# A change to a kernel

A Trainium2 kernel in Tile. Each change is traced through the code before it is run; then its result is given, and at the end why.

## The inputs

From the reference program:

~~~python
kernel_name = 'mk_gnn_preln_d1_gnn_r8_c1a144'
def setup_inputs(seed: int=0):
    np.random.seed(seed)
    _w = jnp.asarray
    def _rec_inputs():
        import jax
        import jax.numpy as jnp
        _gk = jax.random.key(seed)
        x = -0.0005121 + 1.001 * jax.random.normal(jax.random.fold_in(_gk, 1), (12500, 64), jnp.float32)
        _s = jax.random.randint(jax.random.fold_in(_gk, 2), (200000,), 0, 12500, jnp.int32)
        _d = jax.random.randint(jax.random.fold_in(_gk, 3), (200000,), 0, 12500, jnp.int32)
        _loop = jnp.arange(12500, dtype=jnp.int32)
        src = jnp.concatenate([_s, _d, _loop])
        dst = jnp.concatenate([_d, _s, _loop])
        _o = jnp.argsort(dst, stable=True)
        src = src[_o]
        dst = dst[_o]
        edge_attr_32 = -9.77346e-05 + 0.999888 * jax.random.normal(jax.random.fold_in(_gk, 12), (412500, 32), jnp.float32)
        return (x, src, dst, edge_attr_32)
    x, src, dst, edge_attr_32 = _rec_inputs()
    def _L0_gnn_setup():
        import jax, jax.numpy as jnp
        import numpy as np
        N_NODES = 6250
        N_EDGES = 200000
        NODE_DIM = 64
        EDGE_DIM = 32
        UNITS = 64
        def _glorot(key, shape):
            fan_in, fan_out = (shape[0], shape[1])
            lim = jnp.sqrt(6.0 / (fan_in + fan_out))
            return jax.random.uniform(key, shape, jnp.float32, -lim, lim)
        key = jax.random.key(seed)
        ks = jax.random.split(key, 16)
        msg_in = 2 * NODE_DIM + EDGE_DIM
        upd_in = NODE_DIM + UNITS
        return {'node_features': jax.random.normal(ks[0], (N_NODES, NODE_DIM), jnp.float32), 'edge_features': jax.random.normal(ks[1], (N_EDGES, EDGE_DIM), jnp.float32), 'senders': jax.random.randint(ks[2], (N_EDGES,), 0, N_NODES, jnp.int32), 'receivers': jnp.sort(jax.random.randint(ks[3], (N_EDGES,), 0, N_NODES, jnp.int32)), 'W1': _glorot(ks[4], (msg_in, UNITS)), 'b1': jnp.zeros((UNITS,), jnp.float32), 'W2': _glorot(ks[5], (UNITS, UNITS)), 'b2': jnp.zeros((UNITS,), jnp.float32), 'Wa1': _glorot(ks[6], (msg_in, UNITS)), 'ba1': jnp.zeros((UNITS,), jnp.float32), 'Wa2': _glorot(ks[7], (UNITS, 1)), 'ba2': jnp.zeros((1,), jnp.float32), 'Wu1': _glorot(ks[8], (upd_in, UNITS)), 'bu1': jnp.zeros((UNITS,), jnp.float32), 'Wu2': _glorot(ks[9], (UNITS, UNITS)), 'bu2': jnp.zeros((UNITS,), jnp.float32)}
    _L0_gnn_all = _L0_gnn_setup()
    _L0_gnn_in = {k: v for k, v in _L0_gnn_all.items() if k in ('W1', 'b1', 'W2', 'b2', 'Wa1', 'ba1', 'Wa2', 'ba2', 'Wu1', 'bu1', 'Wu2', 'bu2')}
    del _L0_gnn_all
    return {'x': x, 'src': src, 'dst': dst, 'edge_attr_32': edge_attr_32, 'L0_gnn_W1': _L0_gnn_in['W1'], 'L0_gnn_b1': _L0_gnn_in['b1'], 'L0_gnn_W2': _L0_gnn_in['W2'], 'L0_gnn_b2': _L0_gnn_in['b2'], 'L0_gnn_Wa1': _L0_gnn_in['Wa1'], 'L0_gnn_ba1': _L0_gnn_in['ba1'], 'L0_gnn_Wa2': _L0_gnn_in['Wa2'], 'L0_gnn_ba2': _L0_gnn_in['ba2'], 'L0_gnn_Wu1': _L0_gnn_in['Wu1'], 'L0_gnn_bu1': _L0_gnn_in['bu1'], 'L0_gnn_Wu2': _L0_gnn_in['Wu2'], 'L0_gnn_bu2': _L0_gnn_in['bu2']}
~~~

## The kernel

This version passes the check below. Parts that the changes do not touch are left out, as marked.

~~~python
from contextlib import ExitStack
import concourse.bass as bass
import concourse.tile as tile
from concourse import bass_isa, mybir
from concourse._compat import with_exitstack
from concourse.masks import make_identity
F32 = mybir.dt.float32
I32 = mybir.dt.int32
AF = mybir.ActivationFunctionType
ALU = mybir.AluOpType
AX = mybir.AxisListType
ENG = mybir.EngineType
PSUM = bass.MemoryType.PSUM
DRAM = bass.MemoryType.DRAM
P = 128
EP = 125
D = 64
DE = 32
U = 64
C = 2 * U
S1 = U + 1
K = 8
G = 16
R = 32
SHIFT = 8
W = R + SHIFT
WR = 64
H = K // 2
E2 = H * EP
B = 4
NQ = 4
NC = 8
TABLES = 4
LOTS = ((0, 24), (24, 24), (48, 24), (72, 24), (96, EP - 96))
ROUNDS = 5
SLOTS = {1: ((5, 1), (4, 0), (4, 1), (3, 0), (3, 1)), 4: ((5, 0), (5, 1), (4, 0), (4, 1), (3, 0))}
ROUND = 12582912.0
QUEUES = [(ENG.SP, 8, 0, 16)]
EPS = 1e-5
NEG = -3.0e38
BIG = 3.0e38
PARTS = [("pair", 4 * C), ("we", C), ("bias", C), ("wu2h", 2 * D), ("wa2", U), ("bu2", D), ("w_bu", U),
         ("w2b", U), ("wu1a", U), ("wu2", D), ("ba2", 1)]
HALVED = 4
WHY = "a receiver's number; windows past the last node are padded"
@with_exitstack
def gnn_kernel(ctx: ExitStack, tc: tile.TileContext, n_edges, x, src, src_row, dst, dst_row, first, edge,
               weights, out):
    nc = tc.nc
    NB = x.shape[0] // P
    T = src.shape[1]
    NG = T // K
    NP = NB * P
    CB = 14 if NB % 14 == 0 else 2
    full = n_edges // EP
    const = ctx.enter_context(tc.tile_pool(name="const", bufs=1))
    dram = ctx.enter_context(tc.tile_pool(name="dram", bufs=1, space=DRAM))
    ts_d = dram.tile([NP, C], F32, name="ts_d")
    tr_d = dram.tile([NP + WR, C], F32, name="tr_d")
    hT_d = dram.tile([2 * D, NB // 2, P], F32, name="hT_d")
    bu_d = dram.tile([U, NB, P], F32, name="bu_d")
    NT = -(-NB // NC)
    bq_d = dram.tile([NT, P, P // 2 * NC], F32, name="bq_d")
    xb_d = dram.tile([NT, P, NC * D], F32, name="xb_d")
    ident = const.tile([P, P], F32, name="ident")
    make_identity(nc, ident)
    w_all = const.tile([P, sum(n for _, n in PARTS)], F32, name="w_all")
    part, at = {}, 0
# ... lines 69 to 71 left out
    nh = sum(n for _, n in PARTS[:HALVED])
    w_pair = part["pair"].rearrange("p (r n) -> p r n", r=2)
    wu2h = part["wu2h"].rearrange("p (h d) -> p h d", h=2)
    we, bias, wa2, bu2_r, ba2_c = (part[k] for k in ("we", "bias", "wa2", "bu2", "ba2"))
    w_bu = part["w_bu"][:D + 1]
    w2b = part["w2b"][:S1]
    wu1a, wu2 = part["wu1a"][:U], part["wu2"][:U]
    src_full = const.tile([P, T], I32, name="src_sb")
    src_sb = src_full[:EP]
    base_sb = const.tile([1, NG + 1], I32, name="base_sb")
    iota_w = const.tile([P, 2, W], F32, name="iota_w")
    nc.gpsimd.iota(iota_w, pattern=[[-SHIFT, 2], [1, W]], base=0, channel_multiplier=0,
                   allow_small_or_imprecise_dtypes=True)
    iota_p = const.tile([P, 1], F32, name="iota_p")
    for r in range(0, P, R):
        nc.gpsimd.iota(iota_p[r:r + R], pattern=[[0, 1]], base=0, channel_multiplier=1,
                       allow_small_or_imprecise_dtypes=True)
    real = const.tile([EP, K], F32, name="real")
    nc.vector.memset(real, 1.0)
    nc.gpsimd.affine_select(real, real, pattern=[[-EP, K]], compare_op=ALU.is_ge, fill=0.0,
                            base=n_edges - 1 - (NG - 1) * K * EP, channel_multiplier=-1)
    unreal = const.tile([EP, K], F32, name="unreal")
    nc.vector.tensor_scalar(unreal, real, 1.0, BIG, op0=ALU.subtract, op1=ALU.mult)
    zero = const.tile([P, P], F32, name="zero")
    nc.vector.memset(zero, 0.0)
    dloc = const.tile([EP, T], F32, name="dloc")
    bj = const.tile([P, NG, 2], F32, name="bj")
    hT = const.tile([2 * D, NB // 2, P], F32, name="hT")
    far = const.tile([EP, 3], F32, name="far")
    wrong = const.tile([EP, 1], I32, name="wrong")
    gather = ctx.enter_context(tc.tile_pool(name="gather", bufs=7))
    with tc.tile_pool(name="node1", bufs=1) as node1, \
            tc.tile_pool(name="node", bufs=2) as node, \
            tc.tile_pool(name="node_ps", bufs=2, space=PSUM) as node_ps:
        x_v = x.rearrange("(p b) d -> p b d", b=NB)
        sizes = [8] + [min(CB, NB - 16 - c) for c in range(0, NB - 16, CB)] + [8] if NB > 16 else [NB]
        chunks = [(sum(sizes[:i]), n) for i, n in enumerate(sizes)]
        xcs = []
        for c, n in chunks:
            xc = node.tile([P, CB, D], F32, name="xc", bufs=min(len(chunks), 8))[:, :n, :]
            nc.sync.dma_start(xc, x_v[:, c:c + n, :])
            xcs.append(xc)
            if c == chunks[min(1, len(chunks) - 1)][0]:
                nc.sync.dma_start(w_all[:, :nh], weights[:, :nh])
                nc.sync.dma_start(w_all[:, nh:], weights[:, nh:])
        nc.sync.dma_start(src_full, src)
        nc.sync.dma_start(base_sb[:, :NG], first)
        dst_full = node1.tile([P, T], I32, name="dst_sb")
        nc.sync.dma_start(dst_full, dst)
        dst_sb = dst_full[:EP]
        base_full = node1.tile([P, NG], I32, name="base_p")
        base_p = base_full[:EP]
        nc.sync.dma_start(base_full, bass.AP(tensor=first.tensor, offset=first.offset,
                                             ap=[[0, P], [1, NG]]))
        pin = tc.keep_in_program_order
        def windows():
            pin(nc.vector.tensor_tensor(dloc.rearrange("p (g k) -> p g k", k=K),
                                        dst_sb.rearrange("p (g k) -> p g k", k=K),
                                        base_p[:, :, None].to_broadcast([EP, NG, K]), ALU.subtract))
            last4 = dloc.rearrange("p (g k) -> p g k", k=K)[:, :, H:]
            pin(nc.vector.tensor_scalar(last4, last4, -float(SHIFT), None, op0=ALU.add))
            pin(nc.vector.tensor_tensor(dloc[:, T - K:], dloc[:, T - K:], real, ALU.mult))
            for h in range(2):
                pin(nc.vector.tensor_scalar(bj[:, :, h], base_full, iota_p, float(SHIFT * h),
                                            op0=ALU.add, op1=ALU.add))
            fall = node1.tile([EP, NG - 1], F32, name="fall")
            pin(nc.vector.tensor_tensor(fall, base_p[:, :NG - 1], base_p[:, 1:], ALU.subtract))
            pin(nc.vector.tensor_reduce(far[:, 2:3], fall, AX.X, ALU.max))
        eps = node1.tile([P, 1], F32, name="eps")
        nc.vector.memset(eps, EPS)
        pin(nc.scalar.activation(node1.tile([P, 1], F32, name="spare"), eps, AF.Sqrt))
        xms, sqs, rstds, hs, tss = ({} for _ in range(5))
        def squares(i):
            subtract(i)
            square(i)
        def subtract(i):
            n = chunks[i][1]
            total = node.tile([P, CB], F32, name="total")[:, :n]
            pin(nc.vector.tensor_reduce(total, xcs[i], AX.X, ALU.add))
            xm = xms[i] = node.tile([P, CB, D], F32, name="xm", bufs=3)[:, :n, :]
            pin(nc.vector.scalar_tensor_tensor(xm, total[:, :, None].to_broadcast([P, n, D]), -1.0 / D,
                                               xcs[i], op0=ALU.mult, op1=ALU.add))
        def square(i):
            n = chunks[i][1]
            sq = sqs[i] = node.tile([P, CB, D], F32, name="sq", bufs=3)[:, :n, :]
            pin(nc.scalar.activation(sq, xms[i], AF.Square))
        def totals(i):
            n = chunks[i][1]
            rstd = rstds[i] = node.tile([P, CB], F32, name="rstd")[:, :n]
            pin(nc.vector.tensor_reduce(rstd, sqs.pop(i), AX.X, ALU.add))
        def deviation(i):
            pin(nc.scalar.activation(rstds[i], rstds[i], AF.Sqrt, bias=eps, scale=1.0 / D))
        def normal(i):
            n = chunks[i][1]
            rstd = rstds.pop(i)
            pin(nc.vector.reciprocal(rstd, rstd))
            h = hs[i] = node.tile([P, CB, D], F32, name="h")[:, :n, :]
            pin(nc.vector.scalar_tensor_tensor(h, xms.pop(i), 0.0,
                                               rstd[:, :, None].to_broadcast([P, n, D]),
                                               op0=ALU.max, op1=ALU.mult))
        def transpose(i):
            c, nn = chunks[i]
            h = hs.pop(i)
            pts = []
            for b in range(0, nn, 8):
                n = min(8, nn - b)
                pt = node_ps.tile([P, 4, P], F32, name="pt")
                for k in range(n // 2):
                    pin(nc.tensor.transpose(pt[:, k, :], h[:, b + 2 * k:b + 2 * k + 2, :], ident))
                q = (c + b) // 2
                pin(nc.scalar.copy(hT[:, q:q + n // 2, :], pt[:, :n // 2, :]))
        def senders(i, first, last):
            c, nn = chunks[i]
            last = min(last, nn)
            if first == 0:
                tss[i] = node.tile([P, CB, C], F32, name="ts")[:, :nn, :]
            ts = tss[i]
            for b in range(first, last, 4):
                m = min(4, last - b)
                pn = node_ps.tile([P, 4, C], F32, name="pn", bufs=4)
                for k in range(0, m, 2):
                    pin(nc.tensor.matmul(pn[:, k:k + 2, :], hT[:, (c + b + k) // 2, :],
                                         w_pair[:, 0], start=True, stop=True))
                pin(nc.scalar.copy(ts[:, b:b + m, :], pn[:, :m, :]))
            if last == nn:
                pin(nc.sync.dma_start(
# ... lines 198 to 200 left out
        if nch > 1:
            squares(1)
        pin(nc.vector.tensor_scalar(w_all[:, :nh], w_all[:, :nh], 0.5, None, op0=ALU.mult))
        for i in range(nch + 1):
            if i < nch:
# ... lines 206 to 208 left out
            if i < nch:
                deviation(i)
            if i >= 2 and chunks[i - 2][1] > 8:
                senders(i - 2, 8, CB)
            if i + 2 < nch:
                subtract(i + 2)
            if i >= 1:
                senders(i - 1, 0, 8 if i < nch else CB)
            if i + 2 < nch:
                square(i + 2)
# ... lines 219 to 221 left out
        for c, nn in chunks:
            tr = node.tile([P, CB, C], F32, name="tr")[:, :nn, :]
            for b in range(0, nn, 4):
                n = min(4, nn - b)
                pn = node_ps.tile([P, 4, C], F32, name="pn", bufs=4)
                for i in range(0, n, 2):
                    pin(nc.tensor.matmul(pn[:, i:i + 2, :], hT[:, (c + b + i) // 2, :],
                                         w_pair[:, 1], start=True, stop=True))
                pin(nc.vector.tensor_tensor(tr[:, b:b + n, :], pn[:, :n, :],
                                            bias[:, None, :].to_broadcast([P, n, C]), ALU.add))
            pin(nc.scalar.dma_start(
                tr_d[:NP, :].rearrange("(p b) f -> p b f", b=NB)[:, c:c + nn, :], tr))
# ... lines 234 to 240 left out
def node_bias(tc, b, v, work, ps):
    nc = tc.nc
    NB, w_bu = v["NB"], v["w_bu"]
    n = min(4, NB - b)
    hb = work.tile([D + 1, 4, P], F32, name="hb", bufs=1)
    nc.vector.memset(hb[D:, :, :], 1.0)
    for r in range(2):
        nc.scalar.dma_start(hb[:D, r:n:2, :], v["hT_d"][r * D:(r + 1) * D, b // 2:(b + n) // 2, :])
    pb = ps.tile([P, 4, P], F32, name="mt")
    nc.tensor.matmul(pb[:U, :n, :], w_bu, hb[:, :n, :], start=True, stop=True)
    return pb[:U, :n, :]
def tile_bias(tc, c, first, v, work, ps, bus):
    nc = tc.nc
    m = min(NC, v["NB"] - c)
    if first:
        bus[c] = work.tile([U, P * NC], F32, name="bu", bufs=1)[:, :P * m]
    elif m <= 4:
        return
    i = 0 if first else 4
    n = min(4, m - i)
    pb = node_bias(tc, c + i, v, work, ps).rearrange("u b (h p) -> u h p b", h=2)
    to = bus[c].rearrange("u (h k p b) -> u k h p b", h=2, k=2, b=m // 2)
    for k in range(i // (m // 2), (i + n) // (m // 2)):
        nc.scalar.copy(to[:, k], pb[:, :, :, k * m // 2 - i:(k + 1) * m // 2 - i])
    if i + n == m:
        for h in range(2):
            nc.scalar.dma_start(v["bq_d"][c // NC, h * U:(h + 1) * U, :P // 2 * m],
                              bus[c][:, h * P // 2 * m:(h + 1) * P // 2 * m])
def halves(ap, c, n, k, NB):
    return ap.rearrange("(h p b) d -> p h b d", h=2, b=NB)[:, :, c + k * n // 2:c + (k + 1) * n // 2, :]
def tile_rest(tc, c, v, work):
    nc = tc.nc
    n = min(NC, v["NB"] - c)
    xt = work.tile([P, 4, P], F32, name="hb", bufs=1).rearrange("p a b -> p (a b)")[:, :n * D]
    for k in range(2):
        nc.scalar.dma_start(
            xt[k * P // 2:(k + 1) * P // 2].rearrange("p (h b d) -> p h b d", h=2, d=D),
            halves(v["x"], c, n, k, v["NB"]))
    xv = xt.rearrange("p (b d) -> p b d", d=D)
    nc.vector.tensor_tensor(xv, xv, v["bu2_r"][:, None, :].to_broadcast([P, n, D]), ALU.add)
    nc.scalar.dma_start(v["xb_d"][c // NC, :, :n * D], xt)
def one_pass(tc, n_edges, v):
    nc = tc.nc
    NB, T, NG, NP, NT = (v[k] for k in ("NB", "T", "NG", "NP", "NT"))
    ident, iota_w, bj, dloc, src_sb, base_sb, real, unreal, far, wrong = (
        v[k] for k in ("ident", "iota_w", "bj", "dloc", "src_sb", "base_sb", "real", "unreal",
                       "far", "wrong"))
    ts_d, tr_d, bq_d, xb_d, edge, dst_row = (
        v[k] for k in ("ts_d", "tr_d", "bq_d", "xb_d", "edge", "dst_row"))
    wa2, ba2_c, w2b, wu1a, wu2h, we, gather = (
        v[k] for k in ("wa2", "ba2_c", "w2b", "wu1a", "wu2h", "we", "gather"))
    ACTS, WINS, AHEAD = 8, 3, 2
    starts = list(range(0, NG - 11, B)) + [NG - 11, NG - 9] + list(range(NG - 7, NG))
    NS = len(starts)
    batch = [sum(1 for i in starts if i <= g) - 1 for g in range(NG)]
    size = [e - i for i, e in zip(starts, starts[1:] + [NG])]
    pin = tc.keep_in_program_order
    with ExitStack() as ctx:
        keep = ctx.enter_context(tc.tile_pool(name="keep", bufs=1))
        NH = NP // 2
        sums = keep.tile([P, NH + 2 * W], F32, name="sums")
        stand = keep.tile([P, NH + 2 * W], F32, name="stand")
        bases = keep.tile([33, NG + 1], I32, name="bases")
# ... lines 304 to 308 left out
        nc.vector.tensor_scalar(base_hi[:, :NG], base_sb[:, :NG], float(W - NH), 0.0,
                                op0=ALU.add, op1=ALU.max)
        nmax = keep.tile([P, NS + 1], F32, name="nmax")
        nc.vector.memset(nmax[:, 0:1], BIG)
        scale = keep.tile([P, NS], F32, name="scale")
        total = keep.tile([P, 1], F32, name="total")
        nc.vector.memset(total, 0.0)
        start = keep.tile([P, 2], F32, name="start")
        nc.vector.memset(start[:, 0:1], 0.0)
        nc.vector.memset(start[:, 1:2], BIG)
        ones = keep.tile([P, P], F32, name="ones")
        nc.vector.memset(ones, 1.0)
        inv = keep.tile([P, 1], F32, name="inv")
        eos = [keep.tile([P, NQ * H * P], F32, name=f"eo{i}") for i in range(2)]
        dbs = keep.tile([P, NQ * H * P], F32, name="dbs")
        hT = v["hT"].rearrange("d b p -> d (b p)")
        stack = keep.tile([2 * D, C], F32, name="stack")
        nc.vector.tensor_tensor(stack, v["w_pair"][:, 0, :C], v["w_pair"][:, 0, C:], ALU.add)
        half = keep.tile([P, 1], F32, name="half")
        nc.vector.memset(half[:D], 0.0)
        nc.vector.memset(half[D:], 1.0)
        w2u = keep.tile([S1, 2, U], F32, name="w2u")
        acts = [keep.tile([EP, K, S1], F32, name=f"acts{i}") for i in range(ACTS)]
        for a in acts:
            nc.vector.memset(a[:, :, U:S1], 1.0)
        wins = [keep.tile([P, 2, 2, C], F32, name=f"wins{i}") for i in range(WINS)]
        for w in wins:
            nc.vector.memset(w, 0.0)
            for r in range(2):
                rows = slice(WR + r * DE, WR + (r + 1) * DE)
                nc.vector.tensor_copy(w[rows, :, r, :], we[rows, None, :].to_broadcast([DE, 2, C]))
        with tc.tile_pool(name="work2", bufs=2) as work2, \
                tc.tile_pool(name="small", bufs=3) as small, \
                tc.tile_pool(name="pre_ps", bufs=AHEAD + 1, space=PSUM) as pre_ps, \
                tc.tile_pool(name="one_ps", bufs=1, space=PSUM) as one_ps:
            pes, gss, lgs, ps_, psums, sps, pps, ees, mts, nums, cols, alone = ({} for _ in range(12))
            w2t_ps = one_ps.tile([P, 4, P], F32, name="mt")[:U, 0, :S1]
            nc.tensor.transpose(w2t_ps, w2b, ident[:S1, :S1])
            w2t = small.tile([U, S1], F32, name="w2t", bufs=1)
            nc.vector.tensor_copy(w2t, w2t_ps)
            w2u_ps = one_ps.tile([P, 4, P], F32, name="mt")[:S1, 0, :U]
            nc.tensor.matmul(w2u_ps, w2t, wu1a, start=True, stop=True)
            for h in range(2):
                nc.vector.tensor_copy(w2u[:, h, :], w2u_ps)
            chosen = {g for g in range(8, NG - 12) if g % ROUNDS in SLOTS}
            def numbers(g):
                if g in chosen:
                    e = (g * K + K - 1) * EP
                    n = nums[g] = small.tile([P, EP], I32, name="num", bufs=3)
                    nc.sync.dma_start(n, bass.AP(tensor=v["src_row"].tensor,
                                                 offset=v["src_row"][:, e:].offset, ap=[[0, P], [1, EP]]))
            def places(g):
                if g not in chosen:
                    return
                n = nums[g]
                near = small.tile([1, EP], F32, name="near", bufs=1)
                to = small.tile([1, EP], I32, name="to", bufs=3)
                pin(nc.vector.tensor_scalar(to, n[0:1], 1, None, op0=ALU.logical_shift_right))
                m = NB // 2
                pin(nc.vector.tensor_scalar(near, to, 1.0 / m, 0.5 / m - 0.5, op0=ALU.mult, op1=ALU.add))
                pin(nc.vector.tensor_scalar(near, near, ROUND, None, op0=ALU.add))
                pin(nc.vector.tensor_scalar(near, near, ROUND, float(1 - m * P), op0=ALU.subtract, op1=ALU.mult))
                pin(nc.vector.scalar_tensor_tensor(to, to, float(P), near, op0=ALU.mult, op1=ALU.add))
                pin(nc.vector.tensor_scalar(n, n, 1, None, op0=ALU.bitwise_and))
                cols[g] = small.tile([P, EP], F32, name="cols", bufs=3), to
            def columns(g, first, n):
                if g not in chosen:
                    return
                to, at = cols[g]
                _, regs = nc.values_load_multi_w_load_instructions(
                    at[0:1, first:first + n], engines=[ENG.Activation], min_val=0, max_val=NP // 2 - 1,
                    skip_runtime_bounds_check_because=WHY)
                for i in range(n):
                    pin(nc.scalar.copy(to[:, first + i:first + i + 1], hT[:, bass.ds(regs[i], 1)]))
            def burst(g, k):
                for i in (3, 4, 5):
                    slots = SLOTS.get((g + i) % ROUNDS, ())
                    if (i, k) in slots:
                        columns(g + i, *LOTS[slots.index((i, k))])
            rows_at = {}
            dma = {ENG.SP: nc.sync, ENG.Activation: nc.scalar}
            def single(q, g):
                if g < NG - 4:
                    t = g * K + K - 1 - (g in chosen)
                    rows_at[q, g] = small.tile([1, EP], I32, name=f"one_src{q}", bufs=2)
                    nc.sync.dma_start(rows_at[q, g], v["src_row"][:, t * EP:(t + 1) * EP])
            def rows(q, g):
# ... lines 396 to 402 left out
                if at == 0:
                    rows_at.pop((q, g - every), None)
                    if (q, g) in rows_at:
                        alone[g] = work2.tile([EP, C], F32, name=f"one_gs{q}")
                if at == every // 2:
                    single(q, g + every)
                if (q, g) not in rows_at:
                    return
                a = at * n_rows
# ... lines 412 to 419 left out
                for k in range(n):
                    pin(dma[engine].dma_start(alone[g][a + k:a + k + 1, :], ts_d[bass.ds(regs[k], 1), :]))
            at_sp, at_lo, at_hi, bus = {}, {}, {}, {}
            tr_w = bass.AP(tensor=tr_d.tensor, offset=tr_d.offset,
                           ap=[[C, NP + WR - SHIFT], [SHIFT * C, 2], [1, C]])
            def registers(g, engine, at, base=base_sb, top=NP - 1):
                n = min(NQ, NG + (base is not base_sb) - g)
                _, regs = nc.values_load_multi_w_load_instructions(
                    base[0:1, g:g + n], engines=[engine], min_val=0, max_val=top,
                    skip_runtime_bounds_check_because=WHY)
                for i in range(n):
                    at[g + i] = regs[i]
            def load(g):
                t = g * K
                if g % NQ == 0:
                    registers(g, ENG.SP, at_sp)
                gs = gss[g] = gather.tile([P, K, C], F32, name="gs")[:EP]
                for j in range(K - (g in chosen) - (g in alone)):
                    nc.gpsimd.indirect_dma_start(
                        out=gs[:, j, :], out_offset=None, in_=ts_d[:, :],
                        in_offset=bass.IndirectOffsetOnAxis(ap=src_sb[:, t + j:t + j + 1], axis=0))
                if g % NQ == 0:
                    n = min(NQ, NG - g) * E2
                    eo = eos[g // NQ % 2]
                    i = g // NQ % 2
                    db = dbs[i * WR:(i + 1) * WR].bitcast(I32)
                    for i in range(g, min(g + NQ, NG)):
                        e = slice((i - g) * E2, (i - g + 1) * E2)
                        ees[i] = eo[:, e], db[:, e]
                    nc.sync.dma_start(eo[WR:, :n],
                                      edge[:, g * E2:g * E2 + n])
                    for r in range(2):
                        nc.sync.dma_start(
                            db[r * R:(r + 1) * R, :n],
                            bass.AP(tensor=dst_row.tensor, offset=dst_row[r:r + 1, g * E2:].offset,
                                    ap=[[0, R], [1, n]]))
                eo, db = ees.pop(g)
                win = wins[g % WINS]
                for r in range(2):
                    nc.sync.dma_start(win[r * R:(r + 1) * R, :, r, :],
                                      tr_w[bass.ds(at_sp[g], R), :, :])
                for q in range(len(QUEUES)):
                    if QUEUES[q][0] == ENG.SP:
                        rows(q, g)
                for h in range(2):
                    e = slice(h * E2 // 2, (h + 1) * E2 // 2)
                    pin(nc.vector.tensor_scalar(eo[:WR, e], db[:, e], bj[g // NQ % 2 * WR:(g // NQ % 2 + 1) * WR, g, h:h + 1], None,
                                                op0=ALU.is_equal))
                pe = pes[g] = pre_ps.tile([P, K, C], F32, name="pe")[:EP]
                for q in range(H):
                    pin(nc.tensor.matmul(pe[:, 2 * q:2 * q + 2, :], eo[:, q * EP:(q + 1) * EP],
                                         win[:, q // 2, :, :], start=True,
                                         stop=q < H - 1 or g not in chosen))
                if g in chosen:
                    to, _ = cols[g]
                    pin(nc.vector.scalar_tensor_tensor(to, nums[g], half, to, op0=ALU.is_equal, op1=ALU.mult))
                    pin(nc.tensor.matmul(pe[:, K - 1, :], to, stack, start=False, stop=True))
            def begin(g):
                n = K - (g in chosen) - (g in alone)
                pin(nc.vector.tensor_tensor(gss[g][:, :n, :], pes[g][:, :n, :], gss[g][:, :n, :], ALU.add))
                if g in alone:
                    pin(nc.vector.tensor_tensor(gss[g][:, n, :], pes[g][:, n, :], alone.pop(g), ALU.add))
                if g in chosen:
                    pin(nc.vector.tensor_copy(gss[g][:, K - 1, :], pes[g][:, K - 1, :]))
                pin(nc.scalar.activation(pes[g], gss[g], AF.Tanh))
            def end(g, then=None):
                s = batch[g]
                if g == starts[s]:
                    lgs[s] = small.tile([EP, B * K], F32, name="lg")
                gs, th = gss.pop(g), pes.pop(g)
                def message():
                    pin(nc.vector.scalar_tensor_tensor(acts[g % ACTS][:, :, 0:U], th[:, :, U:C], 1.0,
                                                       gs[:, :, U:C], op0=ALU.add, op1=ALU.mult))
                if g < NG - 1:
                    message()
                att = th[:, :, 0:U]
                pin(nc.vector.scalar_tensor_tensor(att, th[:, :, 0:U], 1.0, gs[:, :, 0:U],
                                                   op0=ALU.add, op1=ALU.mult))
                pin(nc.vector.tensor_tensor(att, att, wa2[:EP, None, :].to_broadcast([EP, K, U]),
                                            ALU.mult))
                k = (g - starts[s]) * K
                pin(nc.vector.tensor_reduce(lgs[s][:, k:k + K], att, AX.X, ALU.add))
                if then:
                    then()
# ... lines 504 to 507 left out
            def top(s):
                n = size[s] * K
                lg = lgs[s]
                pin(nc.vector.tensor_tensor(lg[:, :n], lg[:, :n], ba2_c[:EP].to_broadcast([EP, n]), ALU.add))
                if s == NS - 1:
                    pin(nc.vector.tensor_tensor(lg[:, n - K:n], lg[:, n - K:n], real, ALU.mult))
                    pin(nc.vector.tensor_tensor(lg[:, n - K:n], lg[:, n - K:n], unreal, ALU.add))
                mx = small.tile([EP, 1], F32, name="mx")
                pin(nc.vector.tensor_reduce(mx, lg[:, :n], AX.X, ALU.max))
                mt = one_ps.tile([P, 4, P], F32, name="mt")[:, 0, :EP]
                pin(nc.tensor.transpose(mt, mx.to_broadcast([EP, P]), ident[:EP, :EP]))
                return mt
            def weigh(s):
                n = size[s] * K
                gm = small.tile([P, 1], F32, name="gm")
                pin(nc.vector.tensor_reduce(gm, mts.pop(s), AX.X, ALU.max, negate=True))
                pin(nc.vector.tensor_tensor(nmax[:, s + 1:s + 2], gm, nmax[:, s:s + 1], ALU.min))
                fall = small.tile([P, 1], F32, name="fall")
                pin(nc.vector.tensor_tensor(fall, nmax[:, s + 1:s + 2], nmax[:, s:s + 1], ALU.subtract))
                pin(nc.scalar.activation(scale[:, s:s + 1], fall, AF.Exp))
                p = ps_[s] = small.tile([EP, B * K], F32, name="p")
                psum = small.tile([EP, 1], F32, name="psum")
                pin(nc.scalar.activation(p[:, :n], lgs.pop(s)[:, :n], AF.Exp, bias=nmax[:EP, s + 1:s + 2],
                                         accum_out=psum))
                psums[s] = psum
            def by_node(g):
                k = (g - starts[batch[g]]) * K
                wt = work2.tile([EP, K, W], F32, name="wt")
                p = ps_[batch[g]]
                for j in range(K):
                    pin(nc.vector.tensor_scalar(wt[:, j, :], iota_w[:EP, j // H, :],
                                                dloc[:, g * K + j:g * K + j + 1],
                                                p[:, k + j:k + j + 1],
                                                op0=ALU.is_equal, op1=ALU.mult))
                sp = sps[g] = one_ps.tile([P, 4, P], F32, name="sp")[:S1, 0, :W]
                for j in range(K):
                    pin(nc.tensor.matmul(sp, acts[g % ACTS][:, j, :], wt[:, j, :],
                                         start=j == 0, stop=j == K - 1))
            def out_of(g):
                sp = sps[g]
                ss = sps[g] = work2.tile([S1, W], F32, name="ss")
                pin(nc.scalar.copy(ss, sp))
            def project(g):
                pp = pps[g] = one_ps.tile([P, 4, P], F32, name="mt")[:, 0, :W]
                pin(nc.tensor.matmul(pp, w2u.rearrange("s h u -> s (h u)"), sps.pop(g),
                                     start=True, stop=True))
            def put(g, part=None):
                if g % NQ == 0 and g not in at_lo:
                    registers(g, ENG.DVE, at_lo, base_lo, NH + W)
                    registers(g, ENG.DVE, at_hi, base_hi, NH + W)
                s = batch[g]
                for h, at in enumerate((at_lo, at_hi)):
                    rows, cols = slice(h * U, (h + 1) * U), bass.ds(at[g], W)
                    if part != "stand":
                        pp = pps[g]
                        if g == starts[s]:
                            pin(nc.vector.scalar_tensor_tensor(sums[rows, cols], sums[rows, cols],
                                                               scale[rows, s:s + 1], pp[rows],
                                                               op0=ALU.mult, op1=ALU.add))
                        else:
                            pin(nc.vector.tensor_tensor(sums[rows, cols], sums[rows, cols], pp[rows],
                                                        ALU.add))
                    if part != "sums":
                        pin(nc.vector.tensor_copy(stand[rows, cols],
                                                  nmax[rows, s + 1:s + 2].to_broadcast([U, W])))
            assert NB % 2 == 0 and NT <= 13
            bs, xs, spare = {}, {}, {}
            def width(t):
                return min(NC, NB - t * NC)
            def inputs(t):
                n = P // 2 * NC
                if t < 8:
                    i = (t // 4 + (NG - 1) // NQ + 1) % 2
                    bs[t], xs[t] = eos[i][:, t % 4 * n:(t % 4 + 1) * n], hT[:, t * n:(t + 1) * n]
                else:
                    gs = gather.tile([P, K, C], F32, name="gs").rearrange("p k c -> p (k c)")
                    bs[t], xs[t] = gs[:, :n], gs[:, n:]
                m = width(t)
                bs[t], xs[t] = bs[t][:, :P // 2 * m], xs[t][:, :m * D]
                nc.sync.dma_start(bs[t], bq_d[t, :, :P // 2 * m])
                nc.sync.dma_start(xs[t], xb_d[t, :, :m * D])
            at, weighed = [None, None], [0]
            def weigh_upto(s):
                while weighed[0] <= s:
                    weigh(weighed[0])
                    weighed[0] += 1
            def totals(s):
                pin(nc.vector.scalar_tensor_tensor(total[:EP], total[:EP], scale[:EP, s:s + 1], psums.pop(s),
                                                   op0=ALU.mult, op1=ALU.add))
            def sum_up(g):
                one, two = at
                if one is not None:
                    out_of(one)
                yield
                if two is not None:
                    put(two)
                yield
                if one is not None:
                    project(one)
                if g is not None:
                    s = batch[g]
                    weigh_upto(s)
# ... lines 610 to 617 left out
            for g in range(NG):
                more = None
                if done <= g - B - 1 or g >= NG - 14 and done < g - 3 or g >= NG - 8 and done < g - 2 or \
                        g >= NG - 6 and done < g - 1 or g >= NG - 4 and done < g:
                    more, done = sum_up(done), done + 1
# ... lines 623 to 662 left out
                if g == min(44, NG):
                    worst = small.tile([EP, 1], F32, name="worst", bufs=1)
                    pin(nc.vector.tensor_reduce(worst, far, AX.X, ALU.max))
                    worst_ps = one_ps.tile([P, 4, P], F32, name="mt")[:EP, 0, :EP]
# ... lines 667 to 689 left out
            free = [gather.tile([P, K, C], F32, name="gs").rearrange("p k c -> p (k c)") for _ in range(2)]
            free.append(hT[:, 8 * P // 2 * NC:8 * P // 2 * NC + K * C])
            uts, outs = ([f[:, i * P // 2 * NC:(i + 1) * P // 2 * NC] for f in free] for i in range(2))
            free_ps = [pre_ps.tile([P, K, C], F32, name="pe").rearrange("p k c -> p (k c)") for _ in range(3)]
# ... lines 694 to 696 left out
            def factor(t):
                n = width(t)
                if t in (1, 2):
                    acts_ps.append(one_ps.tile([P, 4, P], F32, name=(None, "sp", "mt")[t]).rearrange("p k c -> p (k c)"))
                fac = facs[t] = acts_ps[t % 3][:, :P // 2 * n]
                pin(nc.scalar.activation(fac.rearrange("u (p b) -> u p b", b=n),
                                         fv[:, :, t * NC:t * NC + n], AF.Exp, bias=last, scale=-1.0))
            def first(t):
                n = width(t)
                fac, ut = facs.pop(t), uts[t % 3][:, :P // 2 * n]
                for k in range(2):
                    pin(nc.vector.scalar_tensor_tensor(
                        ut.rearrange("u (k p i) -> u k p i", k=2, i=n // 2)[:, k],
                        sv[:, :, t * NC + k * n // 2:t * NC + (k + 1) * n // 2], inv,
                        fac.rearrange("u (p k i) -> u k p i", k=2, i=n // 2)[:, k],
                        op0=ALU.mult, op1=ALU.mult))
                pin(nc.gpsimd.tensor_tensor(ut, ut, bs.pop(t), ALU.add))
            def silu(t):
                n = P // 2 * width(t)
                ut, th = uts[t % 3][:, :n], acts_ps[t % 3][:, :n]
                pin(nc.scalar.activation(th, ut, AF.Tanh, scale=0.5))
                pin(nc.vector.scalar_tensor_tensor(ut, th, 1.0, ut, op0=ALU.add, op1=ALU.mult))
            def second(t):
                n = width(t) // 2
                uv = uts[t % 3][:, :P * n].rearrange("u (m i) -> u i m", i=n)
                po = pos[t] = free_ps[1 + t % 2][:, :H * 2 * D].rearrange("p (i h d) -> p i h d", h=2, d=D)[:, :n]
                for i in range(n):
                    pin(nc.tensor.matmul(po[:, i, :, :], uv[:, i], wu2h, start=True, stop=True))
            def rest(t):
                n = width(t)
                res = outs[t % 3][:, :n * D]
                rv, xv = (a.rearrange("p (h i d) -> p i h d", h=2, d=D) for a in (res, xs.pop(t)))
                pin(nc.vector.tensor_tensor(rv, pos.pop(t), xv, ALU.add))
                for k in range(2):
                    nc.sync.dma_start(
                        halves(v["out"], t * NC, n, k, NB),
                        res[k * P // 2:(k + 1) * P // 2].rearrange("p (h b d) -> p h b d", h=2, d=D))
            all_ps = one_ps.tile([P, 4, P], F32, name="mt")[:, 0, :]
# ... lines 735 to 752 left out
def general(tc, n_edges, v, dst):
    nc = tc.nc
    NB, T, NG, NP, CB, full = (v[k] for k in ("NB", "T", "NG", "NP", "CB", "full"))
    ident, src_sb, ts_d, tr_d, edge, dram = (
        v[k] for k in ("ident", "src_sb", "ts_d", "tr_d", "edge", "dram"))
    wa2, ba2_c, bu2_r, w2b, wu1a, wu2, bu_d, w_edge = (
        v[k] for k in ("wa2", "ba2_c", "bu2_r", "w2b", "wu1a", "wu2", "bu_d", "we"))
    with ExitStack() as ctx:
        keep = ctx.enter_context(tc.tile_pool(name="keep_g", bufs=1))
        act_d = dram.tile([EP, T, S1], F32, name="act_d")
        sum_d = [dram.tile([NP + P, S1], F32, name=f"sum_d{r}") for r in range(TABLES)]
        before = keep.tile([EP, EP], F32, name="before")
        nc.vector.memset(before, 1.0)
        nc.gpsimd.affine_select(before, before, pattern=[[-1, EP]], compare_op=ALU.is_gt, fill=0.0,
                                base=0, channel_multiplier=1)
        spare = keep.tile([EP, 1], F32, name="spare")
        nc.gpsimd.iota(spare, pattern=[[0, 1]], base=NP, channel_multiplier=1,
                       allow_small_or_imprecise_dtypes=True)
        dst_sb = keep.tile([EP, T], I32, name="dst_g")
        nc.sync.dma_start(dst_sb, dst)
        dstf = keep.tile([EP, T], F32, name="dstf")
        nc.vector.tensor_copy(dstf, dst_sb)
        logit = keep.tile([EP, T], F32, name="logit")
        zero = keep.tile([P, 9 * S1], F32, name="zero_g")
# ... lines 777 to 783 left out
        with tc.tile_pool(name="bu_g", bufs=2) as work, \
                tc.tile_pool(name="bu_g_ps", bufs=2, space=PSUM) as bu_ps:
            for b in range(0, NB, 4):
                n = min(4, NB - b)
                bu = work.tile([U, 4, P], F32, name="bu_g")[:, :n, :]
                nc.scalar.copy(bu, node_bias(tc, b, v, work, bu_ps))
                nc.sync.dma_start(bu_d[:, b:b + n, :], bu)
        with tc.tile_pool(name="gather_g", bufs=2) as gather, \
                tc.tile_pool(name="edge_g", bufs=2) as work, \
                tc.tile_pool(name="edge_g_ps", bufs=2, space=PSUM) as edge_ps:
            for g in range(0, T, G):
                ng = min(G, T - g)
                et = work.tile([DE, 2, G // 2 * EP], F32, name="et")
# ... lines 797 to 799 left out
                act = work.tile([EP, G, S1], F32, name="act")
                nc.vector.memset(act[:, :, U:S1], 1.0)
                for k in range(0, ng, K):
                    gs = gather.tile([EP, K, C], F32, name="gs_g")
                    gd = gather.tile([EP, K, C], F32, name="gd_g")
# ... lines 805 to 810 left out
                    pe = edge_ps.tile([P, K, C], F32, name="pe_g")[:EP]
# ... lines 812 to 818 left out
                    att = work.tile([EP, K, U], F32, name="att_g")
# ... lines 820 to 828 left out
        top = keep.tile([P, 1], F32, name="top")
        nc.vector.memset(top, NEG)
        nc.vector.tensor_reduce(top[:EP], logit, AX.X, ALU.max)
        top_all = keep.tile([P, 1], F32, name="top_all")
        nc.gpsimd.partition_all_reduce(top_all, top, P, bass_isa.ReduceOp.max)
        nc.vector.tensor_scalar(top_all, top_all, -1.0, None, op0=ALU.mult)
        nc.scalar.activation(logit, logit, AF.Exp, bias=top_all[:EP])
        total = keep.tile([P, 1], F32, name="total_g")
        nc.vector.memset(total, 0.0)
        nc.vector.tensor_reduce(total[:EP], logit, AX.X, ALU.add)
        inv = keep.tile([P, 1], F32, name="inv_g")
        nc.gpsimd.partition_all_reduce(inv, total, P, bass_isa.ReduceOp.add)
        nc.vector.reciprocal(inv, inv)
        with tc.tile_pool(name="sums_g", bufs=2) as work, \
                tc.tile_pool(name="sums_g_ps", bufs=2, space=PSUM) as sums_ps:
            for g in range(0, T, G):
                ng = min(G, T - g)
                act = work.tile([EP, G, S1], F32, name="act")
                nc.sync.dma_start(act[:, :ng, :], act_d[:, g:g + ng, :])
                for k in range(0, ng, K):
                    t = g + k
                    mine = dstf[:, t:t + K]
                    row = sums_ps.tile([P, K, P], F32, name="row")[:EP, :, :EP]
# ... lines 852 to 854 left out
                    same = work.tile([EP, K, EP], F32, name="same")
                    nc.vector.tensor_tensor(same, row, mine[:, :, None].to_broadcast([EP, K, EP]), ALU.is_equal)
                    weight = work.tile([EP, K, EP], F32, name="weight")
# ... lines 858 to 860 left out
                    later = work.tile([EP, K], F32, name="later")
                    nc.vector.tensor_reduce(later, same, AX.X, ALU.max)
                    away = work.tile([EP, K], F32, name="away")
                    nc.vector.tensor_scalar(away, mine, -1.0, spare, op0=ALU.mult, op1=ALU.add)
                    nc.vector.tensor_tensor(away, away, later, ALU.mult)
                    to = work.tile([EP, K], I32, name="to")
                    nc.vector.tensor_tensor(to, away, mine, ALU.add)
                    ps = sums_ps.tile([P, K, P], F32, name="ps_g")[:EP]
# ... lines 869 to 871 left out
                    sm = work.tile([EP, K, S1], F32, name="sm")
# ... lines 873 to 881 left out
        with tc.tile_pool(name="upd_g", bufs=2) as work, \
                tc.tile_pool(name="upd_g_ps", bufs=2, space=PSUM) as upd_ps:
            for c in range(0, NB, CB):
                part = work.tile([P, TABLES, CB, S1], F32, name="part")
# ... lines 886 to 889 left out
                xc = work.tile([P, CB, D], F32, name="xc_g")
                nc.sync.dma_start(xc, x_v[:, c:c + CB, :])
                res = work.tile([P, CB, D], F32, name="res_g")
                for b in range(0, CB, 4):
                    n = min(4, CB - b)
                    pa = upd_ps.tile([S1, 4, P], F32, name="pa")
                    for i in range(n):
                        nc.tensor.transpose(pa[:, i, :], part[:, 0, b + i, :], ident)
                    sT = work.tile([S1, 4, P], F32, name="sT")
                    nc.vector.tensor_copy(sT[:, :n, :], pa[:, :n, :])
                    pg = upd_ps.tile([U, 4, P], F32, name="pg")
                    nc.tensor.matmul(pg[:, :n, :], w2b, sT[:, :n, :], start=True, stop=True)
                    aT = work.tile([U, 4, P], F32, name="aT")
                    nc.vector.tensor_scalar(aT[:, :n, :], pg[:, :n, :], inv[:U], None, op0=ALU.mult)
                    pu = upd_ps.tile([U, 4, P], F32, name="pu_g")
                    nc.tensor.matmul(pu[:, :n, :], wu1a, aT[:, :n, :], start=True, stop=True)
                    uT = work.tile([U, 4, P], F32, name="uT_g")
                    bb = work.tile([U, 4, P], F32, name="bb_g")
# ... lines 908 to 910 left out
                    po = upd_ps.tile([P, 4, D], F32, name="po_g")
# ... lines 912 to 917 left out
_WEIGHTS = ["W1", "b1", "W2", "b2", "Wa1", "ba1", "Wa2", "ba2", "Wu1", "bu1", "Wu2", "bu2"]
# ... lines 919 to 939 left out
def kernel(x, src, dst, edge_attr_32, **weights):
# ... lines 941 to 943 left out
    x, src, dst, edge = (np.asarray(a) for a in (x, src, dst, edge_attr_32))
# ... lines 945 to 947 left out
    def padded(a, rows, mode="constant"):
        return np.pad(a, [(0, rows - a.shape[0])] + [(0, 0)] * (a.ndim - 1), mode=mode)
# ... lines 950 to 963 left out
    args = [nc.dram_tensor(k, v.shape, mybir.dt.from_np(v.dtype), kind="ExternalInput").ap()
            for k, v in arrays.items()]
    out = nc.dram_tensor("out_0_dram", (nb * P, D), F32, kind="ExternalOutput").ap()
# ... lines 967 to 971 left out
~~~

## The check

Each version is built for the chip and then run in the instruction-level simulator with its race detector on. The run must end, and the outputs must be finite and agree with the reference within bounds. A version can fail by a data race, a semaphore race, a deadlock, NaN or inf, wrong values, a read of memory that it has not written, or a refusal by the build. The simulator fills memory that was never written with NaN and refuses most reads of bytes that still belong to an earlier tile. Tile gives a tile its slot at its first write; tiles of one tag take their slots in the order in which the code first writes them, while other ready work may be reordered; a deadlock over slots is found when the kernel is built.

## Change 1, to the kernel above

~~~diff
--- before.py
+++ after.py
@@ -36,6 +36,7 @@
 SLOTS = {1: ((5, 1), (4, 0), (4, 1), (3, 0), (3, 1)), 4: ((5, 0), (5, 1), (4, 0), (4, 1), (3, 0))}
 ROUND = 12582912.0
 QUEUES = [(ENG.SP, 8, 0, 16)]
+RAW = 4
 EPS = 1e-5
 NEG = -3.0e38
 BIG = 3.0e38
@@ -100,6 +101,14 @@
     far = const.tile([EP, 3], F32, name="far")
     wrong = const.tile([EP, 1], I32, name="wrong")
     gather = ctx.enter_context(tc.tile_pool(name="gather", bufs=7))
+    raw_src = const.tile([P, RAW * K], I32, name="raw_src")
+    nc.scalar.dma_start(raw_src, src[:, :RAW * K])
+    raws = [gather.tile([P, K, C], F32, name="gs") for _ in range(RAW)]
+    for g in range(RAW):
+        for j in range(K):
+            nc.gpsimd.indirect_dma_start(
+                out=raws[g].rearrange("p k c -> p (k c)")[:EP, j * D:(j + 1) * D], out_offset=None, in_=x[:, :],
+                in_offset=bass.IndirectOffsetOnAxis(ap=raw_src[:EP, g * K + j:g * K + j + 1], axis=0))
     with tc.tile_pool(name="node1", bufs=1) as node1, \
             tc.tile_pool(name="node", bufs=2) as node, \
             tc.tile_pool(name="node_ps", bufs=2, space=PSUM) as node_ps:
@@ -137,7 +146,7 @@
             fall = node1.tile([EP, NG - 1], F32, name="fall")
             pin(nc.vector.tensor_tensor(fall, base_p[:, :NG - 1], base_p[:, 1:], ALU.subtract))
             pin(nc.vector.tensor_reduce(far[:, 2:3], fall, AX.X, ALU.max))
-        eps = node1.tile([P, 1], F32, name="eps")
+        eps = const.tile([P, 1], F32, name="eps")
         nc.vector.memset(eps, EPS)
         pin(nc.scalar.activation(node1.tile([P, 1], F32, name="spare"), eps, AF.Sqrt))
         xms, sqs, rstds, hs, tss = ({} for _ in range(5))
@@ -429,12 +438,36 @@
                     skip_runtime_bounds_check_because=WHY)
                 for i in range(n):
                     at[g + i] = regs[i]
+            def features(g):
+                gs = gss[g] = v["raws"][g][:EP]
+                xg, xm = (gs[:, h * H:(h + 1) * H, :].rearrange("p k (r d) -> p (k r) d", d=D) for h in range(2))
+                total = small.tile([EP, K], F32, name="raw_t", bufs=1)
+                pin(nc.vector.tensor_reduce(total, xg, AX.X, ALU.add))
+                pin(nc.vector.scalar_tensor_tensor(xm, total[:, :, None].to_broadcast([EP, K, D]), -1.0 / D, xg,
+                                                   op0=ALU.mult, op1=ALU.add))
+                pin(nc.scalar.activation(xg, xm, AF.Square))
+                rstd = small.tile([EP, K], F32, name="raw_r", bufs=1)
+                pin(nc.vector.tensor_reduce(rstd, xg, AX.X, ALU.add))
+                pin(nc.scalar.activation(rstd, rstd, AF.Sqrt, bias=v["eps"][:EP], scale=1.0 / D))
+                pin(nc.vector.reciprocal(rstd, rstd))
+                pin(nc.vector.scalar_tensor_tensor(xg, xm, 0.0, rstd[:, :, None].to_broadcast([EP, K, D]),
+                                                   op0=ALU.max, op1=ALU.mult))
+                pt = one_ps.tile([P, 4, P], F32, name="mt")[:, :, :EP]
+                for q in range(H):
+                    pin(nc.tensor.transpose(pt[:, q, :], xg[:, 2 * q:2 * q + 2, :], ident[:EP, :EP]))
+                to = raw_to[g] = v["raws"][g][:, H:, :EP]
+                pin(nc.scalar.copy(to, pt))
+            raw_to = {}
             def load(g):
                 t = g * K
                 if g % NQ == 0:
                     registers(g, ENG.SP, at_sp)
-                gs = gss[g] = gather.tile([P, K, C], F32, name="gs")[:EP]
-                for j in range(K - (g in chosen) - (g in alone)):
+                if g < RAW:
+                    features(g)
+                else:
+                    gss[g] = gather.tile([P, K, C], F32, name="gs")[:EP]
+                gs = gss[g]
+                for j in range(0 if g < RAW else K - (g in chosen) - (g in alone)):
                     nc.gpsimd.indirect_dma_start(
                         out=gs[:, j, :], out_offset=None, in_=ts_d[:, :],
                         in_offset=bass.IndirectOffsetOnAxis(ap=src_sb[:, t + j:t + j + 1], axis=0))
@@ -469,14 +502,20 @@
                 for q in range(H):
                     pin(nc.tensor.matmul(pe[:, 2 * q:2 * q + 2, :], eo[:, q * EP:(q + 1) * EP],
                                          win[:, q // 2, :, :], start=True,
-                                         stop=q < H - 1 or g not in chosen))
+                                         stop=g >= RAW and (q < H - 1 or g not in chosen)))
+                    if g < RAW:
+                        pin(nc.tensor.matmul(pe[:, 2 * q:2 * q + 2, :], raw_to[g][:, q, :], v["w_pair"][:, 0],
+                                             start=False, stop=True))
                 if g in chosen:
                     to, _ = cols[g]
                     pin(nc.vector.scalar_tensor_tensor(to, nums[g], half, to, op0=ALU.is_equal, op1=ALU.mult))
                     pin(nc.tensor.matmul(pe[:, K - 1, :], to, stack, start=False, stop=True))
             def begin(g):
                 n = K - (g in chosen) - (g in alone)
-                pin(nc.vector.tensor_tensor(gss[g][:, :n, :], pes[g][:, :n, :], gss[g][:, :n, :], ALU.add))
+                if g < RAW:
+                    pin(nc.vector.tensor_copy(gss[g], pes[g]))
+                else:
+                    pin(nc.vector.tensor_tensor(gss[g][:, :n, :], pes[g][:, :n, :], gss[g][:, :n, :], ALU.add))
                 if g in alone:
                     pin(nc.vector.tensor_tensor(gss[g][:, n, :], pes[g][:, n, :], alone.pop(g), ALU.add))
                 if g in chosen:
~~~

### Trace

1. The hunks, in order.
- `RAW = 4`: groups 0 to 3 take a new path.
- New `raw_src` `[128, 32]` I32 in `const`, loaded on the Activation queue. Four `gather` tiles of tag `gs` (`[128, 8, 128]` F32, 4 KiB a partition, `bufs=7`) take 32 indirect DMAs from `x` into flat columns 0:512, partitions 0:125.
- `eps` moves from `node1` to `const`.
- New `features(g)`: layer norm inside `raws[g]`, small tags `raw_t` and `raw_r`, PSUM tag `mt` in `one_ps`, and a copy into `raws[g][:, 4:, :125]`. It reads `v["raws"]` and `v["eps"]`.
- `load`: for g < 4, no new `gs` tile and no `ts_d` gather.
- The `pe` matmuls: for g < 4, `stop=False`, followed by a second matmul with `start=False`.
- `begin`: for g < 4, a copy of `pes[g]` over `gss[g]` replaces the add.

2. New names. Do `v["raws"]` and `v["eps"]` exist? The lines that build `v` are left out (234 to 240) and the diff does not touch them, so this cannot be settled from the print. `eps` is written by `nc.vector.memset(eps, EPS)` and now lives in `const`, which outlasts `node1`. `raw_to` is bound before `load` is first called.

3. The early gathers. `raw_src` is written by its own DMA before the gathers read it as offsets, and Tile tracks that read after write. Column `g*K + j` runs 0 to 31, inside `[P, 32]`. Each gather moves one 64-element row of `x` to columns `j*64:(j+1)*64`, so j = 7 ends at column 512. Indices are below 12500 and `x` is padded to `NB*128` rows. `ts_d` and `x_v` both use the `(p b)` row split where printed, so row i is node i. The `ts_d` store itself is cut off at line 198. Indirect DMA is on GpSimd, the engine the Trainium skill, "DMA: Bandwidth & Descriptors", names for it.

4. Views in `features`. `xg` is `gs[:, 0:4, :]` seen as `[125, 8, 64]`, flat columns 0:512, exactly the gathered bytes. `xm` is `gs[:, 4:8, :]`, columns 512:1024, and its first access is the write by `scalar_tensor_tensor`. The sequence is: sum, `xm = x - total/64`, `xg = xm²`, `rstd = sqrt(sum/64 + eps)`, reciprocal, `xg = max(xm, 0) * rstd`. This matches `subtract`, `square`, `totals`, `deviation` and `normal`. All SBUF inputs start at partition 0. With `bufs=1`, `raw_t` is released by its reader in the same call, so no group waits on a later one.

5. Transposes. The input `xg[:, 2q:2q+2, :]` is `[125, 128]` contiguous, the output `pt[:, q, :]` is `[128, 125]` F32, and the identity is `[125, 125]`. The four outputs sit at columns 0, 128, 256 and 384 of one bank and nothing accumulates. Partition `r*64 + d` holds feature d of edge column `2q + r`, the same layout as `hT`. `nc.scalar.copy(to, pt)` reads only the written columns 0:125 of each block and writes 128 partitions over the dead `xm`. The last reader of `xm` precedes it and Tile orders the two. The `mt` slot is freed by that copy.

6. Accumulation in PSUM. Does a `start=True` wipe a partial sum still open? `pe` is `[P, 8, 128]` F32, two banks: q = 0, 1 in the first (columns 0:256, 256:512), q = 2, 3 in the second. The Trainium skill, "PSUM — Partial Sum Buffer", states that a first matmul clears the written-bits of the whole bank on its quadrants but leaves the data, and that matmuls complete in program order.
- q = 0: start, bits cleared, columns 0:256 written and set. The raw matmul then adds there.
- q = 1: start clears the bank's bits, and q = 0's finished sum stays as data. Its own raw matmul adds on 256:512.
- q = 2, 3: the same in the second bank.

The raw matmul is indented inside the `for q` loop and both are pinned, so each group closes before the next start. Both outputs cover partitions 0:125.

7. Values of the added term. `raw_to[g][:, q, :]` is `[128, 125]`, and `w_pair[:, 0]` is `[128, 256]`, already halved with `w_all[:, :nh]`. `senders` forms `ts` rows as `matmul(pn[:, k:k+2, :], hT[:, pair, :], w_pair[:, 0])` and copies them with no bias. The new product therefore gives `pe[e, 2q + r, :]` the `ts_d` row of `src[e, gK + 2q + r]`, the term the gather used to supply.

8. `begin` for g < 4. `tensor_copy(gss[g], pes[g])` overwrites all 1024 columns on partitions 0:125, including `raw_to`. It reads `pe`, which the raw matmuls write last, so their reads of `raw_to` are finished. Tanh and `end` then see the same sum as before.

9. Can a group below 4 be in `chosen` or `alone`? `chosen` starts at 8. For `alone`, `QUEUES` holds `(SP, 8, 0, 16)`, and `rows` calls `single(q, g + every)` at `at == every // 2`, then creates `alone` at `at == 0`. With `every = 8` and 16 rows a call, 8 calls cover 125 rows. The unpacking of `every`, `at` and the key that `alone[g]` is stored under is left out (396 to 402), as is any prologue call to `single`. If a raw group were in `alone`, `begin` would recompute column 7 as `pes + alone`, counting the sender twice. On the printed lines the first `rows_at` entry comes from a call at half a period for the period after, which points to a group of 8 or more.

10. Slots. `gs` has 7. The raws take four at their first gathers, and groups 4, 5, 6 take the other three. Group 7 waits for `raws[0]`, released after `end(0)`, which needs nothing from group 7's gather given `AHEAD = 2`. The removed `ts_d` gathers carried the wait on `ts_d`, which groups 0 to 3 no longer read. PSUM stays at 3×2 + `mt` + `sp` = 8 banks, with no new tag. The early calls to `features` could meet an `mt` held between `top` and `weigh`. However, batch 0 covers groups 0 to 3 (`B = 4`), so `top(0)` needs `end(3)`, which follows `features(3)`.

11. Space. `raw_src` adds 128 bytes a partition, and `eps`, `raw_t` and `raw_r` add 32 bytes or so each. The total cannot be formed from the print.

12. Activation sets. `Sqrt` now falls between `Tanh` calls. The Trainium skill, "ScalarE: Activation LUTs", says the back end places a table load before each activation that needs one, so the cost is time only.

13. Weighing. No fault follows from the printed lines. The riskiest new access is the `start=False` matmul into a bank shared by two q groups, closed by its place inside `for q in range(H)` directly after its own start. The open points, in the order they would be met, are the unseen construction of `v` (a refusal at build), the small SBUF growth, and a raw group in `alone` (wrong values). The forecast is a pass.

Verdict before the run: it passes the check (chance of passing: 77 in 100).

### Result

The version passed the check. It also gave the right result on a Trainium2 chip.

## Why change 1 passed

A near version failed with a data race:

~~~text
PsumBankConflict: PSUM bank conflict (core 0): PE WRITE(pe_821) and the earlier PE WRITE(pe_821) both use PSUM bank 0, partitions 0-31, and nothing orders them: the earlier instruction is PE instruction #155 and engine PE is only synchronized with PE instructions through #153. PSUM collision: two Tensor Engine matmuls from different row tiles (stationary operands at SBUF partitions 0 and 64, tiling mode 64x128) write the same PSUM bank quadrant (partitions 0-124 and 0-124) without ordering. The PE array runs different row tiles of one tiling mode concurrently; on trn2 this is NRT error 1004 (PSUM_COLLISION) at 4 or more fp32 columns per matmul and silently wrong sums at 1-2 columns.
[cut]
~~~

From that version to this one:

~~~diff
--- before.py
+++ after.py
@@ -504,8 +504,7 @@
                                          win[:, q // 2, :, :], start=True,
                                          stop=g >= RAW and (q < H - 1 or g not in chosen)))
-                    for i in range(2 if g < RAW else 0):
-                        h = slice(i * D, (i + 1) * D)
-                        pin(nc.tensor.matmul(pe[:, 2 * q + i, :], raw_to[g][h, q, :], stack[h], start=False,
-                                             stop=i == 1))
+                    if g < RAW:
+                        pin(nc.tensor.matmul(pe[:, 2 * q:2 * q + 2, :], raw_to[g][:, q, :], v["w_pair"][:, 0],
+                                             start=False, stop=True))
                 if g in chosen:
                     to, _ = cols[g]
~~~

The riskiest access is the added matmul into `pe[:, 2 * q:2 * q + 2, :]`, where two q groups share a bank.

The near version split the sender term into two matmuls with `start=False`. Their stationary operands were `raw_to[g][h, q, :]`, with `h` = 0:64 and 64:128, and they wrote `pe[:, 2 * q + i, :]`, adjacent 128-column blocks of one bank on partitions 0-124. The message names this shape: stationary operands "at SBUF partitions 0 and 64, tiling mode 64x128" writing one bank quadrant unordered.

The rule comes from the Trainium skill, "PSUM — Partial Sum Buffer", and the message agrees with it. Different row tiles may not access one PSUM bank at the same time, and software must order them. `pin` gave queue order only.

The passing line, `matmul(pe[:, 2 * q:2 * q + 2, :], raw_to[g][:, q, :], v["w_pair"][:, 0], start=False, stop=True)`, contracts over all 128 partitions in one instruction, as the edge matmul before it does with `eo[:, q * EP:(q + 1) * EP]`. No two row tiles meet in that bank.

Each add also directly follows its own `start=True`, so the next start in that bank clears bits only over a finished sum. The chip run gave the right result.

The trace in hindsight. Steps 6 and 7 decided it. One clause of step 3 has no support: no printed line shows `ts_d` with the `(p b)` row split, since its store is cut; the printed splits are those of `x_v` and `tr_d`. The right values bear out its conclusion that row i is node i. Step 6 picked the right matmul and closed the written-bits risk. It relied on program order without testing the row-tile exception; the 128-partition operand noted in step 7 closes that.

Step 2 left the unprinted construction of `v` open; the build shows `v["raws"]` and `v["eps"]` resolve. Step 9 guessed at the unprinted part of `rows`, and its `every = 8` with 16 rows a call is not confirmed. The right values show no sender counted twice. Step 10's claim that `end(0)` needs nothing from group 7's gather leaned on the partly unprinted main loop; no slot deadlock arose. The space doubt of step 11 is settled by the build.

To carry over. When a change adds matmuls that write a PSUM bank already written by a neighbouring matmul, check the start partition and height of each stationary operand as well as the start flags. Operands from different row tiles of one tiling mode, such as partitions 0:64 and 64:128, are not ordered by queue order in one bank quadrant.
